# A change to a kernel

A Trainium2 kernel in Tile for eight cores. Each change is traced through the code before it is run; then its result is given, and at the end why.

## The inputs

From the reference program:

~~~python
kernel_name = 'mk_flamingo_gated_d2_seqx_r8_63ba83'
~~~

The reference program's inputs, by name, type and shape, before any split over the cores:

~~~text
x: bfloat16 [64, 64, 128]
ctx_1024: bfloat16 [64, 64, 128]
g_xattn: bfloat16 [2]
g_ffn: bfloat16 [2]
L0_xattn_Wq: bfloat16 [128, 128]
L0_xattn_bq: bfloat16 [128]
L0_xattn_Wk: bfloat16 [128, 128]
L0_xattn_bk: bfloat16 [128]
L0_xattn_Wv: bfloat16 [128, 128]
L0_xattn_bv: bfloat16 [128]
L0_ffn_centroids: bfloat16 [8, 128]
L0_ffn_ln_g: bfloat16 [8, 128]
L0_ffn_ln_b: bfloat16 [8, 128]
L0_ffn_w1: bfloat16 [8, 512, 128]
L0_ffn_b1: bfloat16 [8, 512]
L0_ffn_w2: bfloat16 [8, 128, 512]
L0_ffn_b2: bfloat16 [8, 128]
L1_xattn_Wq: bfloat16 [128, 128]
L1_xattn_bq: bfloat16 [128]
L1_xattn_Wk: bfloat16 [128, 128]
L1_xattn_bk: bfloat16 [128]
L1_xattn_Wv: bfloat16 [128, 128]
L1_xattn_bv: bfloat16 [128]
L1_ffn_wg_red: bfloat16 [16, 128]
L1_ffn_wg: bfloat16 [8, 16]
L1_ffn_w1: bfloat16 [8, 128, 512]
L1_ffn_b1: bfloat16 [8, 512]
L1_ffn_w2: bfloat16 [8, 512, 128]
L1_ffn_b2: bfloat16 [8, 128]
~~~

## The kernel

This version passes the check below.

~~~python
import math
import concourse.bass as bass
from concourse import mybir
ALL = ("core_a", "core_b", "hbm")
F32 = mybir.dt.float32
F16 = mybir.dt.float16
BF = mybir.dt.bfloat16
I32 = mybir.dt.int32
A = mybir.ActivationFunctionType
OP = mybir.AluOpType
AX = mybir.AxisListType
ET = mybir.EngineType
NT, E, C = 4, 8, 128
NS = E * C
EPS = 1e-5
def input_shard_spec():
    return {
        "x": (ALL, None, None),
        "ctx_1024": (ALL, None, None),
        "L0_ffn_w1": (ALL, None, None),
        "L0_ffn_w2": (ALL, None, None),
        "L0_ffn_ln_g": (ALL, None),
        "L0_ffn_ln_b": (ALL, None),
        "L0_ffn_b1": (ALL, None),
        "L1_ffn_w1": (ALL, None, None),
        "L1_ffn_w2": (ALL, None, None),
        "L1_ffn_b1": (ALL, None),
    }
def kernel(tc, ins, outs):
    nc = tc.nc
    v, s, g, pe = nc.vector, nc.scalar, nc.gpsimd, nc.tensor
    out = outs[0]
    with (
        tc.sbuf_pool(name="c", bufs=1) as cp,
        tc.sbuf_pool(name="w", bufs=3) as wp,
        tc.psum_pool(name="pm", bufs=2) as pm,
        tc.psum_pool(name="ph", bufs=3) as ph,
        tc.psum_pool(name="py", bufs=2) as py,
        tc.psum_pool(name="pacc", bufs=1) as pacc,
    ):
        def ct(shape, dt, name):
            return cp.tile(shape, dt, name=name)
        def bank(name):
            return pm.tile([128, 512], F32, name=name, tag="pm")
        def bank2(name):
            return ph.tile([128, 512], F32, name=name, tag="pp")
        tok = lambda ap: ap.rearrange("b s d -> (b s) d").rearrange("(T p j) d -> p T j d", p=128, j=2)
        xb = ct([128, NT, 128], BF, "xb")
        cb = ct([128, NT, 128], BF, "cb")
        w1n = ct([128, 4, 128], BF, "w1n")
        w2n = ct([128, 512], BF, "w2n")
        wqkv = ct([128, 6, 128], BF, "wqkv")
        cols = ct([128, 8], BF, "cols")
        gt = ct([128, 4], BF, "gt")
        bvb = ct([128, 2, 128], BF, "bvb")
        b1r = ct([1, 2, 512], BF, "b1r")
        cen = ct([8, 128], BF, "cen")
        wgr = ct([16, 128], BF, "wgr")
        wg = ct([8, 16], BF, "wg")
        b2b = ct([128, 2, E, 128], BF, "b2b")
        w1o = ct([128, 512], BF, "w1o")
        mine = ct([128, 2, 1024], BF, "mine")
        ident = ct([128, 128], BF, "ident")
        ones = ct([128, 128], BF, "ones")
        U = ct([128, 128], BF, "U")
        Cm = ct([128, 128], BF, "Cm")
        identh = ct([128, 128], F16, "identh")
        iotah = ct([128, NS], F16, "iotah")
        sli = ct([128, E], I32, "sli")
        slot = ct([128, E], F32, "slot")
        fi = ct([128, E], F32, "fi")
        rev = ct([128, NT, E], F32, "rev")
        ec = ct([128, NT, E], BF, "ec")
        eps1 = ct([128, 1], F32, "eps1")
        eps2 = ct([128, 1], F32, "eps2")
        one = ct([128, 1], F32, "one")
        negm = ct([128, 128], BF, "negm")
        posm = ct([128, 128], BF, "posm")
        lnsc = ct([128, 1], F32, "lnsc")
        glb = ct([128, 2], BF, "glb")
        gcol = ct([128, 1], F32, "gcol")
        b1h = ct([1, 2, 512], BF, "b1h")
        tg = ct([128, 4], F32, "tg")
        every = ct([128, 2, E, 1024], BF, "every")
        GT = ct([128, 2, 128], BF, "GT")
        u = ct([128, 2], BF, "u")
        wvT = ct([128, 2, 128], BF, "wvT")
        V = ct([128, 2, 4, 128], BF, "V")
        cT = ct([128, 2, 4, 64], BF, "cT")
        Kt = ct([128, 2, 2, 4, 64], BF, "Kt")
        UC = ct([128, 2, 2, 64], F32, "UC")
        gw = ct([128, 2, 2, E], BF, "gw")
        order = tc.manual_schedule(engines={ET.PE, ET.DVE, ET.Activation, ET.Pool, ET.SP})
        order.__enter__()
        nc.sync.dma_start(out=xb[:].rearrange("p (T j) d -> p T j d", j=2), in_=tok(ins["x"][:, :, :]))
        nc.scalar.dma_start(out=wqkv[:, 0, :], in_=ins["L0_xattn_Wq"][:, :])
        nc.sync.dma_start(out=wqkv[:, 1, :], in_=ins["L0_xattn_Wk"][:, :])
        nc.scalar.dma_start(out=cb[:].rearrange("p (T j) d -> p T j d", j=2), in_=tok(ins["ctx_1024"][:, :, :]))
        s.preload_act_table_set("natural_log_exp_and_others")
        nc.sync.dma_start(out=w1n[:], in_=ins["L0_ffn_w1"][0, :, :].rearrange("(p c) d -> p c d", c=4))
        nc.sync.dma_start(out=w2n[:], in_=ins["L0_ffn_w2"][0, :, :])
        nc.sync.dma_start(out=cols[:, 2:3], in_=ins["L0_ffn_ln_g"][:, :].rearrange("o d -> d o"))
        nc.sync.dma_start(out=wqkv[:, 2, :], in_=ins["L0_xattn_Wv"][:, :])
        nc.sync.dma_start(out=bvb[:, 0, :], in_=ins["L0_xattn_bv"][:].partition_broadcast(128))
        nc.sync.dma_start(out=cen[:], in_=ins["L0_ffn_centroids"][:, :])
        nc.sync.dma_start(out=wg[:], in_=ins["L1_ffn_wg"][:, :])
        nc.sync.dma_start(out=wgr[:], in_=ins["L1_ffn_wg_red"][:, :])
        nc.sync.dma_start(out=b2b[:, 0, :, :], in_=ins["L0_ffn_b2"][:, :].partition_broadcast(128))
        nc.sync.dma_start(out=wqkv[:, 3, :], in_=ins["L1_xattn_Wq"][:, :])
        nc.sync.dma_start(out=wqkv[:, 4, :], in_=ins["L1_xattn_Wk"][:, :])
        nc.sync.dma_start(out=wqkv[:, 5, :], in_=ins["L1_xattn_Wv"][:, :])
        nc.sync.dma_start(out=cols[:, 1:2], in_=ins["L1_xattn_bq"][:].unsqueeze(1))
        nc.sync.dma_start(out=bvb[:, 1, :], in_=ins["L1_xattn_bv"][:].partition_broadcast(128))
        nc.sync.dma_start(out=w1o[:], in_=ins["L1_ffn_w1"][0, :, :])
        nc.sync.dma_start(out=mine[:, 1, 512:1024], in_=ins["L1_ffn_w2"][0, :, :].rearrange("(p c) d -> p (c d)", c=4))
        nc.sync.dma_start(out=b1r[:, 1, :], in_=ins["L1_ffn_b1"][:, :])
        nc.sync.dma_start(out=b2b[:, 1, :, :], in_=ins["L1_ffn_b2"][:, :].partition_broadcast(128))
        v.memset(ones[:], 1.0)
        v.memset(eps1[:], EPS)
        v.memset(eps2[:], EPS * EPS)
        v.memset(one[:], 1.0)
        v.memset(lnsc[:], -0.5 * math.log(128.0))
        v.memset(negm[:], -1.0 / 128)
        v.memset(posm[:], 1.0 / 128)
        g.affine_select(out=ident[:], in_=ones[:], compare_op=OP.is_equal, fill=0.0, base=0, pattern=[[-1, 128]], channel_multiplier=1)
        g.dma_start(out=cols[:, 0:1], in_=ins["L0_xattn_bq"][:].unsqueeze(1))
        g.dma_start(out=cols[:, 3:4], in_=ins["L0_ffn_ln_b"][:, :].rearrange("o d -> d o"))
        g.dma_start(out=b1r[:, 0, :], in_=ins["L0_ffn_b1"][:, :])
        g.dma_start(out=gt[:, 0:2], in_=ins["g_xattn"][:].partition_broadcast(128))
        g.dma_start(out=gt[:, 2:4], in_=ins["g_ffn"][:].partition_broadcast(128))
        g.tensor_scalar(Cm[:], ident[:], -1.0 / 128, None, OP.add)
        g.tensor_tensor(glb[:, 0:1], cols[:, 3:4], cols[:, 2:3], OP.subtract)
        g.tensor_scalar(glb[:, 0:1], glb[:, 0:1], 1.0 / 128, None, OP.mult)
        g.tensor_copy(gcol[:], cols[:, 2:3])
        g.tensor_scalar(b1h[:, 0, :], b1r[:, 0, :], 1.0 / 128, None, OP.mult)
        g.affine_select(out=U[:], in_=ones[:], compare_op=OP.is_gt, fill=0.0, base=0, pattern=[[1, 128]], channel_multiplier=-1)
        g.iota(iotah[:], pattern=[[1, NS]], base=0, channel_multiplier=0, allow_small_or_imprecise_dtypes=True)
        def bank3(name):
            return py.tile([128, 512], F32, name=name, tag="py")
        def transposes(src, mk=None):
            pb = (mk or bank)("pm_t")[:].bitcast(BF)[:, 0:len(src) * 128].rearrange("p (a b) -> p a b", b=128)
            for i, a in enumerate(src):
                pe.transpose(pb[:, i, :], a, ident[:])
            return pb
        def halves(ap):
            return ap.rearrange("p (T j) d -> p j T d", j=2)
        def stats(st, mv, x, ts):
            for t in ts:
                v.bn_stats(st[:, t, :], x[:, t, :])
            for t in ts:
                v.bn_aggr(mv[:, t, :], st[:, t, :])
        def rsq(dst, src, mul, eps, bias=0.0):
            s.activation(dst, src, A.Ln, scale=mul, bias=eps)
            s.activation(dst, dst, A.Exp, scale=-0.5, bias=bias)
        def attn_weights_pe(l, mk):
            pg = mk("pm_g")
            pe.matmul(pg[:, 0:128], lhsT=wqkv[:, 3 * l + 1, :], rhs=wqkv[:, 3 * l, :], start=True, stop=True)
            pe.matmul(pg[:, 128:129], lhsT=wqkv[:, 3 * l + 1, :], rhs=cols[:, l:l + 1], start=True, stop=True)
            return pg
        def attn_weights(l, pg):
            gm = ct([128, 1], F32, f"gm{l}")
            v.reduce_sum(gm[:], pg[:, 0:128], axis=AX.X)
            v.tensor_scalar(gm[:], gm[:], -1.0 / 128, None, OP.mult)
            v.tensor_scalar(GT[:, l, :], pg[:, 0:128], gm[:], None, OP.add)
            v.tensor_copy(u[:, l:l + 1], pg[:, 128:129])
        def key_bias(l, mk, scale):
            pu = mk("pm_u")
            for T in range(2):
                for w in range(4):
                    pe.matmul(pu[32 * w:32 * w + 32, T * 64:T * 64 + 64], lhsT=u[:, l:l + 1].to_broadcast([128, 32]), rhs=cT[:, T, w, :], start=True, stop=True)
            s.activation(UC[:, l, :, :].rearrange("p T k -> p (T k)"), pu[:, 0:128], A.Identity, scale=scale)
        def values_t(l, mk):
            pt = transposes([wqkv[:, 3 * l + 2, :]], mk)
            s.copy(wvT[:, l, :], pt[:, 0, :])
        def values(l, mk):
            pv = mk("pm_v")
            pe.matmul(pv[:].rearrange("p (w d) -> p w d", w=4), lhsT=posm[:], rhs=bvb[:, l, :].unsqueeze(1).to_broadcast([128, 4, 128]), start=True, stop=False, skip_group_check=True)
            for T in range(2):
                for w in range(4):
                    pe.matmul(pv[64 * T:64 * T + 64, w * 128:(w + 1) * 128], lhsT=cT[:, T, w, :], rhs=wvT[:, l, :], start=False, stop=True, skip_group_check=True)
            s.copy(V[:, l, :, :].rearrange("p q d -> p (q d)"), pv[:])
        def scores(l, xT, j, mk):
            S = mk("pm_S")[:, 0:128].rearrange("p (T k) -> p T k", T=2)
            for T in range(2):
                for w in range(4):
                    pe.matmul(S[32 * w:32 * w + 32, T, :], lhsT=xT[:, j, T, 32 * w:32 * w + 32], rhs=Kt[:, l, T, w, :], start=True, stop=True)
            return S
        def nothing():
            pass
        def attend(l, x, S, r, name, fills):
            nm = ct([128, 2, 2], F32, name + "nm")
            Sd = ct([128, 2, 2, 64], F32, name + "Sd")
            Ex = ct([128, 2, 2, 64], BF, name + "E")
            sm = ct([128, 2, 2], F32, name + "sm")
            ETr = ct([128, 2, 128], BF, name + "ET")
            for j in range(2):
                for T in range(2):
                    t = 2 * T + j
                    v.scalar_tensor_tensor(Sd[:, j, T, :], S[j][:, T, :], r[:, t:t + 1], UC[:, l, T, :], OP.mult, OP.add)
                v.reduce_max(nm[:, j, :], Sd[:, j, :, :], axis=AX.X, negate=True)
            fills[0]()
            x2 = ct([128, NT, 128], BF, name + "x")
            x2b = x2
            for j in range(2):
                for T in range(2):
                    s.activation(Ex[:, j, T, :], Sd[:, j, T, :], A.Exp, bias=nm[:, j, T:T + 1], accum_out=sm[:, j, T:T + 1])
                pt = transposes([Ex[:, j, :, :].rearrange("p a b -> p (a b)")])
                s.copy(ETr[:, j, :], pt[:, 0, :])
                fills[1 + j]()
            for j in range(2):
                v.reciprocal(sm[:, j, :], sm[:, j, :])
                v.tensor_scalar(sm[:, j, :], sm[:, j, :], tg[:, l:l + 1], None, OP.mult)
                for T in range(2):
                    t = 2 * T + j
                    pO = (bank3 if j == 0 else bank2)("pO")
                    for w in range(4):
                        pe.matmul(pO[32 * w:32 * w + 32, 0:128],
                                  lhsT=ETr[64 * T:64 * T + 64, j, 32 * w:32 * w + 32],
                                  rhs=V[64 * T:64 * T + 64, l, w, :], start=True, stop=True,
                                  tile_position=(64 * T, 32 * w))
                    v.scalar_tensor_tensor(x2[:, t, :], pO[:, 0:128], sm[:, j, T:T + 1], x[:, t, :], OP.mult, OP.add)
            return x2, x2b
        def turn_half(xT, x_, j, mk):
            pt = transposes([x_[:, 2 * T + j, :] for T in range(2)], mk)
            s.copy(xT[:, j, :, :], pt)
        def share(l):
            with tc.collective(replica_groups=[list(range(8))], shared_outs=[every[:, l, :, :]], sems=1) as cc:
                (recv,) = cc.sems
                cc.remote_dma_broadcast_einops(every[:, l, :, :], mine[:, l, :], remote_sem=recv, repeat="R p f -> S p R f")
                cc.wait_inc(recv, 16, acquire=[every[:, l, :, :]])
        def split_gate(l, pu):
            v.tensor_copy(gw[:, l, 0, :], pu)
            v.tensor_tensor(gw[:, l, 1, :], pu, gw[:, l, 0, :], OP.subtract)
        def logits(l, xT):
            plg = bank("pm_lg")
            for j in range(2):
                for T in range(2):
                    t = 2 * T + j
                    for i in range(2):
                        pe.matmul(plg[:, t * 8:t * 8 + 8], lhsT=xT[:, j, T, :], rhs=gw[:, l, i, :], start=(i == 0), stop=(i == 1))
            return plg[:, 0:32].rearrange("p (t e) -> p t e", e=8)
        def route(lg, name, fill=nothing):
            mx = ct([128, NT], F32, name + "mx")
            v.reduce_max(mx[:], lg, axis=AX.X)
            d = ct([128, NT, E], F32, name + "d")
            v.tensor_tensor(d[:], lg, mx[:].unsqueeze(2).to_broadcast([128, NT, E]), OP.subtract)
            eq = ct([128, NT, E], F32, name + "eq")
            v.scalar_tensor_tensor(eq[:], d[:], 0.0, rev[:], OP.is_equal, OP.mult)
            m2 = ct([128, NT], F32, name + "m2")
            v.reduce_max(m2[:], eq[:], axis=AX.X)
            oh = ct([128, NT, E], BF, name + "oh")
            v.tensor_tensor(oh[:], eq[:], m2[:].unsqueeze(2).to_broadcast([128, NT, E]), OP.is_equal)
            pr = bank("pm_r")
            R = pr[:, 0:32].rearrange("p (t e) -> p t e", e=E)
            pe.matmul(R, lhsT=ones[:], rhs=ec[:], start=True, stop=False, skip_group_check=True)
            pe.matmul(R, lhsT=U[:], rhs=oh[:], start=False, stop=False, skip_group_check=True)
            for t in range(NT - 1):
                pe.matmul(R[:, t + 1:NT, :], lhsT=ones[:], rhs=oh[:, t, :].unsqueeze(1).to_broadcast([128, NT - 1 - t, E]), start=False, stop=(t == 2), skip_group_check=True)
            fill()
            g1 = ct([128, NT, E], F32, name + "g1")
            v.tensor_tensor(g1[:], R, oh[:], OP.mult)
            pos = ct([128, NT], F32, name + "pos")
            v.reduce_sum(pos[:], g1[:], axis=AX.X)
            return d, mx, oh, pos
        def ffn(l, xh, pos, name, func, fills):
            P = ct([128, NT, NS], BF, name + "P")
            xs = ct([128, NS], BF, name + "xs")
            posh = ct([128, NT], F16, name + "posh")
            prow = ct([128, 512], F16, name + "prow")
            PT = ct([128, E, 512], BF, name + "PT")
            ysb = ct([128, E, 128], BF, name + "y")
            def place(e):
                v.tensor_scalar(PT[:, e, :], prow[:], slot[:, e:e + 1], None, OP.is_equal)
            v.tensor_copy(posh[:], pos[:])
            pp = bank3("pm_p")
            for t in range(NT):
                pe.matmul(pp[:, t * 128:(t + 1) * 128], lhsT=posh[:, t:t + 1].to_broadcast([128, 128]), rhs=identh[:], start=True, stop=True)
            s.copy(prow[:], pp[:])
            px = [bank2("px") for _ in range(2)]
            for t in range(NT):
                v.tensor_scalar(P[:, t, :], iotah[:], pos[:, t:t + 1], None, OP.is_equal)
                for i in range(2):
                    pe.matmul(px[i][:], lhsT=xh[:, t, :], rhs=P[:, t, i * 512:i * 512 + 512], start=(t == 0), stop=(t == 3))
            fills.get("gather", nothing)()
            for e in range(4):
                place(e)
            s.activation(xs[:, 0:512], px[0][:], A.Identity, bias=one[:])
            v.tensor_scalar(xs[:, 512:1024], px[1][:], 1.0, None, OP.add)
            acc = pacc.tile([128, 512], F32, name="acc", tag="acc")
            W = every[:, l, :, :]
            hs, ys = {}, {}
            def hidden(e):
                hp = ph.tile([128, 4, 128], F32, name="pp", tag="pp")
                for c in range(4):
                    pe.matmul(hp[:, c, :], lhsT=W[:, e, c * 128:(c + 1) * 128], rhs=xs[:, e * C:(e + 1) * C], start=True, stop=True)
                hs[e] = wp.tile([128, 4, 128], BF, name="h", tag="h")
                s.activation(hs[e][:], hp[:], func)
            def down(e):
                q = e // 2
                if e % 2 == 0:
                    ys[q] = bank3("y")
                for c in range(4):
                    pe.matmul(ys[q][:, (e % 2) * 128:(e % 2) * 128 + 128], lhsT=hs[e][:, c, :], rhs=W[:, e, 512 + c * 128:512 + (c + 1) * 128], start=(c == 0), stop=(c == 3))
                if e % 2 == 1:
                    v.tensor_tensor(ysb[:, 2 * q:2 * q + 2, :], ys[q][:, 0:256].rearrange("p (a d) -> p a d", a=2), b2b[:, l, 2 * q:2 * q + 2, :], OP.add)
            def scatter(q):
                for t in (0, 2, 1, 3):
                    for e in (2 * q, 2 * q + 1):
                        pe.matmul(acc[:, t * 128:(t + 1) * 128], lhsT=PT[:, e, t * 128:(t + 1) * 128], rhs=ysb[:, e, :], start=(e == 0 and t == 0), stop=(e == 7), skip_group_check=True)
            hidden(0)
            hidden(1)
            hidden(2)
            for e in range(E):
                if e < 4:
                    place(4 + e)
                down(e)
                fills.get(e, nothing)()
                if e + 3 < E:
                    hidden(e + 3)
                if e % 2 == 0 and e > 1:
                    scatter(e // 2 - 1)
            fills.get("last", nothing)()
            scatter(3)
            return acc
        def normalised(x, mv, r, name):
            nb = ct([128, NT], F32, name + "nb")
            g.tensor_scalar(nb[:], mv[:, :, 0], -1.0, None, OP.mult)
            g.tensor_tensor(nb[:], nb[:], r[:], OP.mult)
            xh = ct([128, NT, 128], BF, name + "xh")
            for t in range(NT):
                s.activation(xh[:, t, :], x[:, t, :], A.Identity, scale=r[:, t:t + 1], bias=nb[:, t:t + 1])
            return xh
        st = ct([128, NT, 6], F32, "st")
        mv0 = ct([128, NT, 2], F32, "mv0")
        for t in range(NT):
            v.bn_stats(st[:, t, :], xb[:, t, :])
        x0T = ct([128, 2, 2, 128], BF, "x0T")
        turn_half(x0T, xb, 0, bank)
        turn_half(x0T, xb, 1, bank)
        pg = attn_weights_pe(0, bank2)
        attn_weights(0, pg)
        pts = [transposes([cb[:, 2 * T + j, :] for j in range(2)], mk) for T, mk in ((0, bank3), (1, bank2))]
        for T in range(2):
            (s.copy if T else v.tensor_copy)(cT[:, T, :, :].rearrange("p w (j i) -> p j w i", j=2), pts[T].rearrange("p j (w i) -> p j w i", w=4))
        for t in range(NT):
            v.bn_aggr(mv0[:, t, :], st[:, t, :])
        for T, mk in ((0, bank3), (1, bank2)):
            pk = mk("pm_k")
            pe.matmul(pk[:, 0:256], lhsT=GT[:, 0, :], rhs=cT[:, T, :, :].rearrange("p w k -> p (w k)"), start=True, stop=True)
            (s.copy if T else v.tensor_copy)(Kt[:, 0, T, :, :].rearrange("p w k -> p (w k)"), pk[:, 0:256])
        r0 = ct([128, NT], F32, "r0")
        rsq(r0[:], mv0[:, :, 1], 1.0, eps1[:], lnsc[:])
        key_bias(0, bank2, 128 ** -0.5)
        S = [scores(0, x0T, j, bank) for j in range(2)]
        values_t(0, bank2)
        w1raw = ct([128, 512], BF, "w1raw")
        w2v = w2n[:].rearrange("p (f c) -> p c f", c=4)
        cenT = ct([128, 8], BF, "cenT")
        values(0, bank2)
        pt1 = transposes([w1n[:, c, :] for c in range(4)], bank2)
        pt2 = transposes([w2v[:, c, :] for c in range(4)], bank2)
        pc1 = bank2("pm_c")
        pe.transpose(pc1[:].bitcast(BF)[:, 0:8], cen[:], ident[0:8, 0:8])
        def fill00():
            v.tensor_copy(cenT[:], pc1[:].bitcast(BF)[:, 0:8])
            s.activation(tg[:], gt[:], A.Exp, scale=2.0)
        def fill01():
            s.copy(w1raw[:], pt1.rearrange("p c f -> p (c f)"))
            v.tensor_scalar(tg[:], tg[:], 1.0, None, OP.add)
            v.reciprocal(tg[:], tg[:])
            v.tensor_scalar(tg[:], tg[:], -2.0, 1.0, OP.mult, OP.add)
        def fill02():
            s.copy(mine[:, 0, 512:1024].rearrange("p (c f) -> p c f", c=4), pt2)
            pc2 = bank("pm_c")
            pe.matmul(pc2[:, 0:8], lhsT=Cm[:], rhs=cenT[:], start=True, stop=True)
            split_gate(0, pc2[:, 0:8])
        x1, x1b = attend(0, xb, S, r0, "a0", (fill00, fill01, fill02))
        pd = bank3("pm_d")
        pe.matmul(pd[:], lhsT=glb[:, 0:1].to_broadcast([128, 128]), rhs=w1raw[:], start=True, stop=False)
        pe.matmul(pd[:].rearrange("p (c f) -> p c f", c=4), lhsT=ones[0:1, :], rhs=b1h[:, 0, :].rearrange("o (f c) -> o c f", c=4), start=False, stop=True)
        v.scalar_tensor_tensor(mine[:, 0, 0:512], w1raw[:], gcol[:], pd[:], OP.mult, OP.add)
        g.iota(sli[:], pattern=[[C, E]], base=0, channel_multiplier=1)
        g.tensor_copy(slot[:], sli[:])
        g.tensor_copy(fi[:], iotah[:, 0:E])
        g.tensor_scalar(rev[:], fi[:].unsqueeze(1).to_broadcast([128, NT, E]), -1.0, 8.0, OP.mult, OP.add)
        g.tensor_copy(ec[:], fi[:].unsqueeze(1).to_broadcast([128, NT, E]))
        g.tensor_copy(identh[:], ident[:])
        wgf = ct([8, 16], F32, "wgf")
        sq = ct([8, 16], F32, "sq")
        nrm = ct([8, 1], F32, "nrm")
        wgu = ct([8, 16], BF, "wgu")
        wguT = ct([16, 8], BF, "wguT")
        gu = ct([128, 2, 8], BF, "gu")
        g.tensor_copy(wgf[:], wg[:])
        g.tensor_tensor(sq[:], wgf[:], wgf[:], OP.mult)
        x1T = ct([128, 2, 2, 128], BF, "x1T")
        turn_half(x1T, x1b, 0, bank)
        turn_half(x1T, x1b, 1, bank)
        mv = ct([128, NT, 2], F32, "f0mv")
        stats(st, mv, x1, (0, 2, 1, 3))
        r1 = ct([128, NT], F32, "f0r1")
        r2 = ct([128, NT], F32, "f0r2")
        lg = logits(0, x1T)
        v.reduce_sum(nrm[:], sq[:], axis=AX.X)
        rsq(r2[:], mv[:, :, 1], 1.0 + EPS, eps2[:])
        xh = normalised(x1, mv, r2, "f0")
        rsq(r1[:], mv[:, :, 1], 1.0, eps1[:])
        v.tensor_scalar(nrm[:], nrm[:], 1e-8, None, OP.max)
        s.activation(nrm[:], nrm[:], A.Ln)
        s.activation(nrm[:], nrm[:], A.Exp, scale=-0.5)
        d, mx, oh, pos = route(lg, "f0")
        al = ct([128, NT], F32, "al")
        r1g = ct([128, NT], F32, "r1g")
        base = ct([128, NT, 128], F32, "base")
        g.tensor_scalar(r1g[:], r1[:], tg[:, 2:3], None, OP.mult)
        g.tensor_tensor(al[:], mx[:], r1[:], OP.mult)
        share(0)
        for t in range(NT):
            g.tensor_scalar(base[:, t, :], x1[:, t, :], mv[:, t, 0:1], r1g[:, t:t + 1], OP.subtract, OP.mult)
        g.tensor_tensor(base[:], base[:], x1[:], OP.add)
        g.tensor_scalar(b1h[:, 1, :], b1r[:, 1, :], 1.0 / 128, None, OP.mult)
        L = {}
        def gather_fill():
            L["pd"] = bank("pm_d")
            pe.matmul(L["pd"][:], lhsT=negm[:], rhs=w1o[:], start=True, stop=False)
            pe.matmul(L["pd"][:], lhsT=ones[0:1, :], rhs=b1h[:, 1, :], start=False, stop=True)
            L["pg"] = attn_weights_pe(1, bank)
            s.activation(al[:], al[:], A.Exp, scale=-1.0)
        def f0():
            v.tensor_scalar(wgu[:], wgf[:], nrm[:], None, OP.mult)
            v.tensor_scalar(al[:], al[:], 1.0, None, OP.add)
        def f1():
            pd1 = L["pd"]
            v.tensor_tensor(mine[:, 1, 0:512].rearrange("p (c f) -> p c f", c=4), w1o[:].rearrange("p (f c) -> p c f", c=4), pd1[:].rearrange("p (f c) -> p c f", c=4), OP.add)
        def f3():
            attn_weights(1, L["pg"])
            L["pc"] = bank("pm_c")
            pe.transpose(L["pc"][:].bitcast(BF)[0:16, 0:8], wgu[:], ident[0:8, 0:8])
            v.tensor_copy(wguT[:], L["pc"][:].bitcast(BF)[0:16, 0:8])
        def f5():
            L["pu"] = bank("pm_c")
            pe.matmul(L["pu"][:, 0:8], lhsT=wgr[:], rhs=wguT[:], start=True, stop=True)
            v.tensor_copy(gu[:, 0, :], L["pu"][:, 0:8])
            v.tensor_tensor(gu[:, 1, :], L["pu"][:, 0:8], gu[:, 0, :], OP.subtract)
            v.reciprocal(al[:], al[:])
            v.tensor_scalar(al[:], al[:], tg[:, 2:3], None, OP.mult)
        def last():
            pk = bank("pm_k")
            pe.matmul(pk[:], lhsT=GT[:, 1, :], rhs=cT[:].rearrange("p T w k -> p (T w k)"), start=True, stop=True)
            s.copy(Kt[:, 1, :, :, :].rearrange("p T w k -> p (T w k)"), pk[:])
            key_bias(1, bank2, 1.0)
            values_t(1, bank2)
        acc = ffn(0, xh, pos, "f0", A.Relu, {"gather": gather_fill, 0: f0, 1: f1, 3: f3, 5: f5, "last": last})
        pu = bank("pm_c")
        for i in range(2):
            pe.matmul(pu[:, 0:8], lhsT=Cm[:], rhs=gu[:, i, :], start=(i == 0), stop=(i == 1))
        split_gate(1, pu[:, 0:8])
        share(1)
        values(1, bank2)
        x2 = ct([128, NT, 128], BF, "x2")
        x2b = x2
        x2T = ct([128, 2, 2, 128], BF, "x2T")
        mv = ct([128, NT, 2], F32, "a1mv")
        ra = ct([128, NT], F32, "a1r")
        tj = lambda ap, j: ap.rearrange("p (T j) -> p j T", j=2)[:, j, :]
        S = []
        for j in range(2):
            for T in range(2):
                t = 2 * T + j
                v.scalar_tensor_tensor(x2[:, t, :], acc[:, t * 128:(t + 1) * 128], al[:, t:t + 1], base[:, t, :], OP.mult, OP.add)
            stats(st, mv, x2, (j, 2 + j))
            turn_half(x2T, x2b, j, bank)
            rsq(tj(ra[:], j), tj(mv[:, :, 1], j), 1.0, eps1[:])
            S.append(scores(1, x2T, j, bank2))
        x3, x3b = attend(1, x2, S, ra, "a1", (nothing,) * 3)
        x3T = ct([128, 2, 2, 128], BF, "x3T")
        turn_half(x3T, x3b, 0, bank)
        turn_half(x3T, x3b, 1, bank)
        mv = ct([128, NT, 2], F32, "f1mv")
        stats(st, mv, x3, (0, 2, 1, 3))
        r1 = ct([128, NT], F32, "f1r1")
        rsq(r1[:], mv[:, :, 1], 1.0, eps1[:])
        lg = logits(1, x3T)
        xh = normalised(x3, mv, r1, "f1")
        d, mx, oh, pos = route(lg, "f1")
        sc = ct([128, NT], F32, "sc")
        ex = ct([128, NT, E], F32, "ex")
        g.tensor_tensor(ex[:], d[:], r1[:].unsqueeze(2).to_broadcast([128, NT, E]), OP.mult)
        s.activation(ex[:], ex[:], A.Exp)
        s.preload_act_table_set("gelu_and_others")
        def f0():
            v.reduce_sum(sc[:], ex[:], axis=AX.X)
        def f1():
            v.reciprocal(sc[:], sc[:])
            v.tensor_scalar(sc[:], sc[:], tg[:, 3:4], None, OP.mult)
        acc = ffn(1, xh, pos, "f1", A.Gelu, {0: f0, 1: f1})
        xo = ct([128, NT, 128], BF, "xo")
        allx = ct([128, 2, 8, 256], BF, "allx")
        ov = out[:, :, :].rearrange("b s d -> (b s) d").rearrange("(r T p j) d -> p T r j d", p=128, T=2, j=2)
        for t in range(NT):
            v.scalar_tensor_tensor(xo[:, t, :], acc[:, t * 128:(t + 1) * 128], sc[:, t:t + 1], x3[:, t, :], OP.mult, OP.add)
        with tc.collective(replica_groups=[list(range(8))], shared_outs=[allx[:]], sems=2) as cc:
            for T in range(2):
                cc.remote_dma_broadcast_einops(allx[:, T, :, :], xo[:, 2 * T:2 * T + 2, :].rearrange("p j d -> p (j d)"), remote_sem=cc.sems[T], repeat="R p f -> S p R f")
            for T in range(2):
                cc.wait_inc(cc.sems[T], 16, acquire=[allx[:, T, :, :]])
        for T in range(2):
            for r in range(0, 8, 4):
                (nc.sync if r == 0 else nc.scalar).dma_start(out=ov[:, T, r:r + 4, :, :], in_=allx[:, T, r:r + 4, :].rearrange("p r (j d) -> p r j d", j=2))
        order.__exit__(None, None, None)
~~~

## The check

Each version is built for the chip and then run in the instruction-level simulator with its race detector on. The run must end, and the outputs must be finite and agree with the reference within bounds. A version can fail by a data race, a semaphore race, a deadlock, NaN or inf, wrong values, a read of memory that it has not written, or a refusal by the build. The simulator fills memory that was never written with NaN and refuses most reads of bytes that still belong to an earlier tile. Tile gives a tile its slot at its first write; tiles of one tag take their slots in the order in which the code first writes them, while other ready work may be reordered; a deadlock over slots is found when the kernel is built.

## Change 1, to the kernel above

~~~diff
--- before.py
+++ after.py
@@ -79,7 +79,6 @@
         lnsc = ct([128, 1], F32, "lnsc")
         glb = ct([128, 2], BF, "glb")
         gcol = ct([128, 1], F32, "gcol")
-        b1h = ct([1, 2, 512], BF, "b1h")
         tg = ct([128, 4], F32, "tg")
         every = ct([128, 2, E, 1024], BF, "every")
         GT = ct([128, 2, 128], BF, "GT")
@@ -132,7 +131,6 @@
         g.tensor_tensor(glb[:, 0:1], cols[:, 3:4], cols[:, 2:3], OP.subtract)
         g.tensor_scalar(glb[:, 0:1], glb[:, 0:1], 1.0 / 128, None, OP.mult)
         g.tensor_copy(gcol[:], cols[:, 2:3])
-        g.tensor_scalar(b1h[:, 0, :], b1r[:, 0, :], 1.0 / 128, None, OP.mult)
         g.affine_select(out=U[:], in_=ones[:], compare_op=OP.is_gt, fill=0.0, base=0, pattern=[[1, 128]], channel_multiplier=-1)
         g.iota(iotah[:], pattern=[[1, NS]], base=0, channel_multiplier=0, allow_small_or_imprecise_dtypes=True)
         def bank3(name):
@@ -170,14 +168,15 @@
                     pe.matmul(pu[32 * w:32 * w + 32, T * 64:T * 64 + 64], lhsT=u[:, l:l + 1].to_broadcast([128, 32]), rhs=cT[:, T, w, :], start=True, stop=True)
             s.activation(UC[:, l, :, :].rearrange("p T k -> p (T k)"), pu[:, 0:128], A.Identity, scale=scale)
         def values_t(l, mk):
-            pt = transposes([wqkv[:, 3 * l + 2, :]], mk)
-            s.copy(wvT[:, l, :], pt[:, 0, :])
+            return transposes([wqkv[:, 3 * l + 2, :]], mk)
         def values(l, mk):
             pv = mk("pm_v")
             pe.matmul(pv[:].rearrange("p (w d) -> p w d", w=4), lhsT=posm[:], rhs=bvb[:, l, :].unsqueeze(1).to_broadcast([128, 4, 128]), start=True, stop=False, skip_group_check=True)
             for T in range(2):
                 for w in range(4):
                     pe.matmul(pv[64 * T:64 * T + 64, w * 128:(w + 1) * 128], lhsT=cT[:, T, w, :], rhs=wvT[:, l, :], start=False, stop=True, skip_group_check=True)
+            return pv
+        def values_copy(l, pv):
             s.copy(V[:, l, :, :].rearrange("p q d -> p (q d)"), pv[:])
         def scores(l, xT, j, mk):
             S = mk("pm_S")[:, 0:128].rearrange("p (T k) -> p T k", T=2)
@@ -187,29 +186,33 @@
             return S
         def nothing():
             pass
+        heat = pacc.tile([128, 512], F32, name="heat", tag="acc")
+        def warm(n):
+            for _ in range(n):
+                pe.matmul(heat[:, 0:128], lhsT=ident[:], rhs=ident[:], start=True, stop=True)
         def attend(l, x, S, r, name, fills):
             nm = ct([128, 2, 2], F32, name + "nm")
             Sd = ct([128, 2, 2, 64], F32, name + "Sd")
             Ex = ct([128, 2, 2, 64], BF, name + "E")
             sm = ct([128, 2, 2], F32, name + "sm")
             ETr = ct([128, 2, 128], BF, name + "ET")
+            x2 = ct([128, NT, 128], BF, name + "x")
             for j in range(2):
                 for T in range(2):
                     t = 2 * T + j
                     v.scalar_tensor_tensor(Sd[:, j, T, :], S[j][:, T, :], r[:, t:t + 1], UC[:, l, T, :], OP.mult, OP.add)
                 v.reduce_max(nm[:, j, :], Sd[:, j, :, :], axis=AX.X, negate=True)
-            fills[0]()
-            x2 = ct([128, NT, 128], BF, name + "x")
-            x2b = x2
             for j in range(2):
                 for T in range(2):
-                    s.activation(Ex[:, j, T, :], Sd[:, j, T, :], A.Exp, bias=nm[:, j, T:T + 1], accum_out=sm[:, j, T:T + 1])
+                    s.activation(Ex[:, j, T, :], Sd[:, j, T, :], A.Exp, bias=nm[:, j, T:T + 1])
+                fills[j]()
                 pt = transposes([Ex[:, j, :, :].rearrange("p a b -> p (a b)")])
-                s.copy(ETr[:, j, :], pt[:, 0, :])
-                fills[1 + j]()
+                v.tensor_copy(ETr[:, j, :], pt[:, 0, :])
+                fills[2 + j]()
+            v.reduce_sum(sm[:], Ex[:], axis=AX.X)
+            v.reciprocal(sm[:], sm[:])
+            v.tensor_scalar(sm[:], sm[:], tg[:, l:l + 1], None, OP.mult)
             for j in range(2):
-                v.reciprocal(sm[:, j, :], sm[:, j, :])
-                v.tensor_scalar(sm[:, j, :], sm[:, j, :], tg[:, l:l + 1], None, OP.mult)
                 for T in range(2):
                     t = 2 * T + j
                     pO = (bank3 if j == 0 else bank2)("pO")
@@ -219,7 +222,7 @@
                                   rhs=V[64 * T:64 * T + 64, l, w, :], start=True, stop=True,
                                   tile_position=(64 * T, 32 * w))
                     v.scalar_tensor_tensor(x2[:, t, :], pO[:, 0:128], sm[:, j, T:T + 1], x[:, t, :], OP.mult, OP.add)
-            return x2, x2b
+            return x2
         def turn_half(xT, x_, j, mk):
             pt = transposes([x_[:, 2 * T + j, :] for T in range(2)], mk)
             s.copy(xT[:, j, :, :], pt)
@@ -233,6 +236,7 @@
             v.tensor_tensor(gw[:, l, 1, :], pu, gw[:, l, 0, :], OP.subtract)
         def logits(l, xT):
             plg = bank("pm_lg")
+            warm(3)
             for j in range(2):
                 for T in range(2):
                     t = 2 * T + j
@@ -248,6 +252,7 @@
             v.scalar_tensor_tensor(eq[:], d[:], 0.0, rev[:], OP.is_equal, OP.mult)
             m2 = ct([128, NT], F32, name + "m2")
             v.reduce_max(m2[:], eq[:], axis=AX.X)
+            warm(16)
             oh = ct([128, NT, E], BF, name + "oh")
             v.tensor_tensor(oh[:], eq[:], m2[:].unsqueeze(2).to_broadcast([128, NT, E]), OP.is_equal)
             pr = bank("pm_r")
@@ -271,6 +276,7 @@
             ysb = ct([128, E, 128], BF, name + "y")
             def place(e):
                 v.tensor_scalar(PT[:, e, :], prow[:], slot[:, e:e + 1], None, OP.is_equal)
+            warm(6)
             v.tensor_copy(posh[:], pos[:])
             pp = bank3("pm_p")
             for t in range(NT):
@@ -282,10 +288,13 @@
                 for i in range(2):
                     pe.matmul(px[i][:], lhsT=xh[:, t, :], rhs=P[:, t, i * 512:i * 512 + 512], start=(t == 0), stop=(t == 3))
             fills.get("gather", nothing)()
-            for e in range(4):
+            for e in range(2):
                 place(e)
-            s.activation(xs[:, 0:512], px[0][:], A.Identity, bias=one[:])
+            for i in range(2):
+                s.activation(xs[:, i * 256:i * 256 + 256], px[0][:, i * 256:i * 256 + 256], A.Identity, bias=one[:])
             v.tensor_scalar(xs[:, 512:1024], px[1][:], 1.0, None, OP.add)
+            place(2)
+            place(3)
             acc = pacc.tile([128, 512], F32, name="acc", tag="acc")
             W = every[:, l, :, :]
             hs, ys = {}, {}
@@ -324,8 +333,7 @@
             return acc
         def normalised(x, mv, r, name):
             nb = ct([128, NT], F32, name + "nb")
-            g.tensor_scalar(nb[:], mv[:, :, 0], -1.0, None, OP.mult)
-            g.tensor_tensor(nb[:], nb[:], r[:], OP.mult)
+            v.scalar_tensor_tensor(nb[:], mv[:, :, 0], -1.0, r[:], OP.mult, OP.mult)
             xh = ct([128, NT, 128], BF, name + "xh")
             for t in range(NT):
                 s.activation(xh[:, t, :], x[:, t, :], A.Identity, scale=r[:, t:t + 1], bias=nb[:, t:t + 1])
@@ -339,46 +347,46 @@
         turn_half(x0T, xb, 1, bank)
         pg = attn_weights_pe(0, bank2)
         attn_weights(0, pg)
+        for t in range(NT):
+            v.bn_aggr(mv0[:, t, :], st[:, t, :])
         pts = [transposes([cb[:, 2 * T + j, :] for j in range(2)], mk) for T, mk in ((0, bank3), (1, bank2))]
         for T in range(2):
             (s.copy if T else v.tensor_copy)(cT[:, T, :, :].rearrange("p w (j i) -> p j w i", j=2), pts[T].rearrange("p j (w i) -> p j w i", w=4))
-        for t in range(NT):
-            v.bn_aggr(mv0[:, t, :], st[:, t, :])
+        r0 = ct([128, NT], F32, "r0")
+        rsq(r0[:], mv0[:, :, 1], 1.0, eps1[:], lnsc[:])
+        pt1 = transposes([w1n[:, c, :] for c in range(4)], bank)
         for T, mk in ((0, bank3), (1, bank2)):
             pk = mk("pm_k")
             pe.matmul(pk[:, 0:256], lhsT=GT[:, 0, :], rhs=cT[:, T, :, :].rearrange("p w k -> p (w k)"), start=True, stop=True)
             (s.copy if T else v.tensor_copy)(Kt[:, 0, T, :, :].rearrange("p w k -> p (w k)"), pk[:, 0:256])
-        r0 = ct([128, NT], F32, "r0")
-        rsq(r0[:], mv0[:, :, 1], 1.0, eps1[:], lnsc[:])
         key_bias(0, bank2, 128 ** -0.5)
-        S = [scores(0, x0T, j, bank) for j in range(2)]
-        values_t(0, bank2)
+        ptv = values_t(0, bank2)
+        S = [scores(0, x0T, j, mk) for j, mk in ((0, bank3), (1, bank))]
+        s.copy(wvT[:, 0, :], ptv[:, 0, :])
         w1raw = ct([128, 512], BF, "w1raw")
         w2v = w2n[:].rearrange("p (f c) -> p c f", c=4)
         cenT = ct([128, 8], BF, "cenT")
-        values(0, bank2)
-        pt1 = transposes([w1n[:, c, :] for c in range(4)], bank2)
+        s.copy(w1raw[:], pt1.rearrange("p c f -> p (c f)"))
+        pv = values(0, bank2)
         pt2 = transposes([w2v[:, c, :] for c in range(4)], bank2)
-        pc1 = bank2("pm_c")
-        pe.transpose(pc1[:].bitcast(BF)[:, 0:8], cen[:], ident[0:8, 0:8])
+        pd = bank3("pm_d")
+        pe.matmul(pd[:], lhsT=glb[:, 0:1].to_broadcast([128, 128]), rhs=w1raw[:], start=True, stop=False)
+        pe.matmul(pd[:].rearrange("p (c f) -> p c f", c=4), lhsT=posm[0:1, :], rhs=b1r[:, 0, :].rearrange("o (f c) -> o c f", c=4), start=False, stop=True)
         def fill00():
-            v.tensor_copy(cenT[:], pc1[:].bitcast(BF)[:, 0:8])
+            values_copy(0, pv)
+        def fill01():
             s.activation(tg[:], gt[:], A.Exp, scale=2.0)
-        def fill01():
-            s.copy(w1raw[:], pt1.rearrange("p c f -> p (c f)"))
+            s.copy(mine[:, 0, 512:1024].rearrange("p (c f) -> p c f", c=4), pt2)
+        def fill02():
+            v.scalar_tensor_tensor(mine[:, 0, 0:512], w1raw[:], gcol[:], pd[:], OP.mult, OP.add)
+        def fill03():
             v.tensor_scalar(tg[:], tg[:], 1.0, None, OP.add)
             v.reciprocal(tg[:], tg[:])
             v.tensor_scalar(tg[:], tg[:], -2.0, 1.0, OP.mult, OP.add)
-        def fill02():
-            s.copy(mine[:, 0, 512:1024].rearrange("p (c f) -> p c f", c=4), pt2)
-            pc2 = bank("pm_c")
-            pe.matmul(pc2[:, 0:8], lhsT=Cm[:], rhs=cenT[:], start=True, stop=True)
-            split_gate(0, pc2[:, 0:8])
-        x1, x1b = attend(0, xb, S, r0, "a0", (fill00, fill01, fill02))
-        pd = bank3("pm_d")
-        pe.matmul(pd[:], lhsT=glb[:, 0:1].to_broadcast([128, 128]), rhs=w1raw[:], start=True, stop=False)
-        pe.matmul(pd[:].rearrange("p (c f) -> p c f", c=4), lhsT=ones[0:1, :], rhs=b1h[:, 0, :].rearrange("o (f c) -> o c f", c=4), start=False, stop=True)
-        v.scalar_tensor_tensor(mine[:, 0, 0:512], w1raw[:], gcol[:], pd[:], OP.mult, OP.add)
+        x1 = x1b = attend(0, xb, S, r0, "a0", (fill00, fill01, fill02, fill03))
+        pc1 = bank("pm_c")
+        pe.transpose(pc1[:].bitcast(BF)[:, 0:8], cen[:], ident[0:8, 0:8])
+        s.copy(cenT[:], pc1[:].bitcast(BF)[:, 0:8])
         g.iota(sli[:], pattern=[[C, E]], base=0, channel_multiplier=1)
         g.tensor_copy(slot[:], sli[:])
         g.tensor_copy(fi[:], iotah[:, 0:E])
@@ -393,6 +401,7 @@
         gu = ct([128, 2, 8], BF, "gu")
         g.tensor_copy(wgf[:], wg[:])
         g.tensor_tensor(sq[:], wgf[:], wgf[:], OP.mult)
+        share(0)
         x1T = ct([128, 2, 2, 128], BF, "x1T")
         turn_half(x1T, x1b, 0, bank)
         turn_half(x1T, x1b, 1, bank)
@@ -400,31 +409,32 @@
         stats(st, mv, x1, (0, 2, 1, 3))
         r1 = ct([128, NT], F32, "f0r1")
         r2 = ct([128, NT], F32, "f0r2")
+        pc2 = bank3("pm_c")
+        pe.matmul(pc2[:, 0:8], lhsT=Cm[:], rhs=cenT[:], start=True, stop=True)
+        split_gate(0, pc2[:, 0:8])
         lg = logits(0, x1T)
         v.reduce_sum(nrm[:], sq[:], axis=AX.X)
         rsq(r2[:], mv[:, :, 1], 1.0 + EPS, eps2[:])
+        v.tensor_scalar(nrm[:], nrm[:], 1e-8, None, OP.max)
         xh = normalised(x1, mv, r2, "f0")
         rsq(r1[:], mv[:, :, 1], 1.0, eps1[:])
-        v.tensor_scalar(nrm[:], nrm[:], 1e-8, None, OP.max)
         s.activation(nrm[:], nrm[:], A.Ln)
         s.activation(nrm[:], nrm[:], A.Exp, scale=-0.5)
         d, mx, oh, pos = route(lg, "f0")
         al = ct([128, NT], F32, "al")
         r1g = ct([128, NT], F32, "r1g")
         base = ct([128, NT, 128], F32, "base")
-        g.tensor_scalar(r1g[:], r1[:], tg[:, 2:3], None, OP.mult)
-        g.tensor_tensor(al[:], mx[:], r1[:], OP.mult)
-        share(0)
         for t in range(NT):
             g.tensor_scalar(base[:, t, :], x1[:, t, :], mv[:, t, 0:1], r1g[:, t:t + 1], OP.subtract, OP.mult)
         g.tensor_tensor(base[:], base[:], x1[:], OP.add)
-        g.tensor_scalar(b1h[:, 1, :], b1r[:, 1, :], 1.0 / 128, None, OP.mult)
         L = {}
         def gather_fill():
             L["pd"] = bank("pm_d")
             pe.matmul(L["pd"][:], lhsT=negm[:], rhs=w1o[:], start=True, stop=False)
-            pe.matmul(L["pd"][:], lhsT=ones[0:1, :], rhs=b1h[:, 1, :], start=False, stop=True)
+            pe.matmul(L["pd"][:], lhsT=posm[0:1, :], rhs=b1r[:, 1, :], start=False, stop=True)
             L["pg"] = attn_weights_pe(1, bank)
+            v.tensor_scalar(r1g[:], r1[:], tg[:, 2:3], None, OP.mult)
+            v.tensor_tensor(al[:], mx[:], r1[:], OP.mult)
             s.activation(al[:], al[:], A.Exp, scale=-1.0)
         def f0():
             v.tensor_scalar(wgu[:], wgf[:], nrm[:], None, OP.mult)
@@ -449,14 +459,15 @@
             pe.matmul(pk[:], lhsT=GT[:, 1, :], rhs=cT[:].rearrange("p T w k -> p (T w k)"), start=True, stop=True)
             s.copy(Kt[:, 1, :, :, :].rearrange("p T w k -> p (T w k)"), pk[:])
             key_bias(1, bank2, 1.0)
-            values_t(1, bank2)
+            ptv = values_t(1, bank2)
+            s.copy(wvT[:, 1, :], ptv[:, 0, :])
         acc = ffn(0, xh, pos, "f0", A.Relu, {"gather": gather_fill, 0: f0, 1: f1, 3: f3, 5: f5, "last": last})
         pu = bank("pm_c")
         for i in range(2):
             pe.matmul(pu[:, 0:8], lhsT=Cm[:], rhs=gu[:, i, :], start=(i == 0), stop=(i == 1))
         split_gate(1, pu[:, 0:8])
         share(1)
-        values(1, bank2)
+        pv1 = values(1, bank2)
         x2 = ct([128, NT, 128], BF, "x2")
         x2b = x2
         x2T = ct([128, 2, 2, 128], BF, "x2T")
@@ -472,7 +483,7 @@
             turn_half(x2T, x2b, j, bank)
             rsq(tj(ra[:], j), tj(mv[:, :, 1], j), 1.0, eps1[:])
             S.append(scores(1, x2T, j, bank2))
-        x3, x3b = attend(1, x2, S, ra, "a1", (nothing,) * 3)
+        x3 = x3b = attend(1, x2, S, ra, "a1", (lambda: values_copy(1, pv1), nothing, nothing, nothing))
         x3T = ct([128, 2, 2, 128], BF, "x3T")
         turn_half(x3T, x3b, 0, bank)
         turn_half(x3T, x3b, 1, bank)
~~~

### Trace

1. The diff, hunk by hunk.
   - `b1h` and its two Pool writers go. Both bias matmuls now use `posm[0:1, :]` with `b1r`.
   - `values_t` returns its transpose bank, `values` returns `pv`, and `values_copy` writes `V`.
   - `heat` is one tile in `pacc`, tag `"acc"`. `warm(n)` writes `heat[:, 0:128]` on PE.
   - `attend` drops `accum_out`, sums `Ex` on DVE, moves the `ETr` copy to DVE, takes four fills and returns only `x2`.
   - `logits` gains `warm(3)`, `route` `warm(16)` and `ffn` `warm(6)`. The `xs` copy is split in two, and `place(2)` and `place(3)` move.
   - `normalised` computes `nb` in one DVE instruction.
   - Prologue: `bn_aggr`, `rsq`, `pt1`, the scores bank, `pd`, `pc1`, `pc2` and `split_gate` move.
   - `share(0)` moves up, and `r1g` and `al` move into `gather_fill` on DVE.
   - Layer 1: `pv1` is copied in the first fill of `attend`.

2. Bias. `b1h` was `b1r/128`, multiplied by `ones`. The new form is 1/128 times `b1r`. 1/128 is a power of two, so the product is the same. `posm` is memset by DVE before any use, and `posm[0:1, :]` and `b1r[:, 0, :]` both lie on partition 0. This closes.

3. `attend`. `Ex` is `[128, 2, 2, 64]`, and `reduce_sum` over X gives `[128, 2, 2]`, which matches `sm`. The sum now takes bf16-rounded values, the same ones that multiply V, so the ratio stays consistent. In layer 0 `tg` is finished in `fill03`, which runs at j=1 (`fills[2 + j]` = `fills[3]`) before `v.tensor_scalar(sm[:], sm[:], tg[:, l:l + 1], ...)`. `fill01` issues the Exp of `tg` at j=1, ahead of it. V is written in `fills[0]` before `pO` reads it, in both layers. This closes.

4. Could prologue slots in `pm` (2), `py` (2) and `ph` (3) form a cycle?
   - `pm`: the two `x0T` halves, `pt1`, then S[1]. `pt1` is drained by `s.copy(w1raw...)` on ACT before the attend transposes need a bank. The first attend transpose takes `pt1`'s slot and the second waits for S[1], whose last read is on DVE in the first loop.
   - `ph`: pg, pts[1], pk, pu, ptv, pv, pt2. pv needs ptv or an older slot, all read by copies issued earlier. pv is drained in `fill00` and pt2 in `fill01`, both ahead of the j=1 `pO`.
   - `py`: pts[0], pk, S[0], pd. S[0] is last read by DVE early, and pd is read in `fill02`, before the j=0 `pO` tiles.
   No cycle appears.

5. Gate. `pc1` is transposed after `attend`, `cenT` is copied on ACT, `pc2` uses it, and `split_gate(0, ...)` is traced before `logits(0, x1T)`. `mine[:, 0, ...]` is written in `fill01` and `fill02`, before the moved `share(0)`. This closes.

6. Who writes `r1g` before the base loop reads it? The loop is `g.tensor_scalar(base[:, t, :], x1[:, t, :], mv[:, t, 0:1], r1g[:, t:t + 1], ...)`, directly after `base` is made. The old writer on Pool stood just above it. The only writer is now `v.tensor_scalar(r1g[:], r1[:], tg[:, 2:3], ...)` inside `gather_fill`, which `ffn(0, ...)` calls later. All four trips, t=0 to 3, therefore read columns of `r1g` that nothing has written. Traced in this order, the pair is a read followed by a write, so no edge puts the write first. In the simulator those bytes are NaN. This is a fault. `al` has no such trouble, since its DVE write precedes its Exp inside `gather_fill`.

7. `heat` and `acc`. `pacc` has `bufs=1`, and both `heat` and each `acc` have tag `"acc"`: one slot of one bank. PSUM stands at 2+3+2+1 = 8 banks, so there is no other. PE writes in program order:
   - `warm(3)` in `logits(0)`, where `heat` takes the slot at its first write;
   - `warm(16)` in `route` and `warm(6)` in `ffn(0)`;
   - `scatter(0)` of `ffn(0)`, the first write of layer 0's `acc`;
   - `warm(3)` in `logits(1)`, `warm(16)`, `warm(6)` in `ffn(1)`: the same `heat` object;
   - the scatter of layer 1's `acc`.

8. Does `heat` free its slot before `scatter(0)`? It is one object made once: `heat = pacc.tile(...)` stands outside `warm`. Its release depends on all its accessors, and the last of these is `warm(6)` in `ffn(1)`. Layer 0's `acc` needs that release for its only slot. On PE, under `manual_schedule` with `ET.PE`, `warm(6)` of `ffn(1)` stands behind `scatter(0)` of `ffn(0)`. Moreover `logits(1)` needs `x3T`, which comes from `x2`, which reads `acc`. So `acc` waits for `heat`, and the last of `heat` waits behind `acc`. No other slot breaks the cycle, and reordering is excluded by the fixed PE order.

9. Remaining places. `nb` takes `mv[:, :, 0]` and `r` with a scalar of -1.0, the same product. The `xs` halves cover 0:256 and 256:512, with 512:1024 from `px[1]`. `place(0..3)` still precede `scatter(0)`. In layer 1, `pv1` holds one `ph` slot while S[0] and S[1] take the other two, and all three are drained before the j=1 `pO`. These close.

10. Weighing. Two faults hold on every schedule: the slot cycle between `heat` and `acc`, and the read of `r1g` before its writer. Slots are settled while the kernel is built, and the cycle is found there. The NaN bytes of `r1g` matter once instructions run. The forecast is a deadlock over the single `"acc"` slot, with the unwritten `r1g` second should the builder object to that read earlier.

Verdict before the run: it deadlocks (chance of passing: 3 in 100).

### Result

The version deadlocked.

~~~text
concourse.bass_interp.DeadlockException: Deadlock detected!
Tile acc_524 (needed by I-588, InstMatmult from kernel.py::318) is waiting for a slot of tag 'acc' (without tag= or offset=, a tile's tag is its name) of pool 'pacc' (bufs=1); all of that tag's slots are held by heat_200.
If the tiles on a line above must be live at the same time, raise bufs= for their tag or give some of them another tag.
Core 0, ins I-589, InstMatmult from kernel.py::318 deadlocked waiting for instruction I-588, InstMatmult from kernel.py::318 to start in instruction I-589
Core 0, ins I-590, InstMatmult from kernel.py::318 deadlocked waiting for instruction I-589, InstMatmult from kernel.py::318 to start in instruction I-590
Core 0, ins I-594, InstMatmult from kernel.py::318 deadlocked waiting for instruction I-589, InstMatmult from kernels/tile_own_0
~~~

## Trying a fix

Step 8 found it: acc_524, first written by I-588, waits for the one 'acc' slot of 'pacc', held by heat_200, whose later accessors stand behind I-588. Each warm call needs its own heat tile. Step 6's r1g read also needs its DVE writer ahead of the base loop.

~~~diff
--- before.py
+++ after.py
@@ -187,6 +187,6 @@
         def nothing():
             pass
-        heat = pacc.tile([128, 512], F32, name="heat", tag="acc")
         def warm(n):
+            heat = pacc.tile([128, 512], F32, name="heat", tag="acc")
             for _ in range(n):
                 pe.matmul(heat[:, 0:128], lhsT=ident[:], rhs=ident[:], start=True, stop=True)
@@ -425,4 +425,5 @@
         r1g = ct([128, NT], F32, "r1g")
         base = ct([128, NT, 128], F32, "base")
+        v.tensor_scalar(r1g[:], r1[:], tg[:, 2:3], None, OP.mult)
         for t in range(NT):
             g.tensor_scalar(base[:, t, :], x1[:, t, :], mv[:, t, 0:1], r1g[:, t:t + 1], OP.subtract, OP.mult)
@@ -434,5 +435,4 @@
             pe.matmul(L["pd"][:], lhsT=posm[0:1, :], rhs=b1r[:, 1, :], start=False, stop=True)
             L["pg"] = attn_weights_pe(1, bank)
-            v.tensor_scalar(r1g[:], r1[:], tg[:, 2:3], None, OP.mult)
             v.tensor_tensor(al[:], mx[:], r1[:], OP.mult)
             s.activation(al[:], al[:], A.Exp, scale=-1.0)
~~~

Each heat tile ends with its own matmuls, before acc is first written. Layer 0's acc is last read for x2, ahead of the warm calls of layer 1, so the slot passes on in PE order. PSUM stays at 8 banks. r1g is written before Pool reads it; its inputs r1 and tg come from earlier instructions. The remaining risk is a further fault in the reordered prologue that the deadlock hid. Chance of passing: 88 in 100.

The patched version passed the check.

The run confirms that the two mends together pass the check; neither was run alone, and the patched version was not run on a chip. The patch cures the slot cycle and puts the `r1g` write before its readers. It keeps every `warm` matmul. A `heat` tile for each `warm` call is more than the cure needs: one per layer, last written before that layer's `acc` is first written, would break the cycle as well. It gives up the place of that write in `gather_fill`: DVE now issues it before `ffn` copies `pos`. Moving the `base` loop behind the write inside `gather_fill` is another place to mend.

## Why change 1 failed

A tile takes its slot at its first write and gives it back only after its last access, and PE keeps its written order under `tc.manual_schedule`. Before the change only the two `acc` tiles used this tag, and layer 0's was read out for `x2` before layer 1's was first written.

For `r1g`, a read is ordered behind a write only when the write is traced first. Before the change Pool wrote `r1g` above the `base` loop.

On a chip. The build stops while the instructions are being ordered, so no program exists and nothing reaches a chip.

The trace in hindsight. Steps 7 and 8 decided it: one slot, one long-lived `heat`, fixed PE order. The run confirmed both the holder and the waiter.

Step 6's fault is plain in the code, but no run shows its outcome: the failing version stopped at the deadlock, and the patched version mends both faults at once.

To carry over. When a scratch tile shares a `bufs=1` tag with another tile, check that the last use of whichever is written first can finish before the other's first write; a tile made once outside a helper that writes it lives at least until the helper's last call. When a write moves into a function that is called later, check that its readers move behind it.
